# A change to a kernel

A Trainium2 kernel in raw Bass. Each change is traced through the code before it is run; then its result is given, and at the end why.

## The inputs

From the reference program:

~~~python
kernel_name = 'mk_prb_d1_jaxref_r8_62fd6f'
~~~

The reference program's inputs, by name, type and shape:

~~~text
L0_attn_x: float32 [16, 512, 128]
L0_attn_c_attn_w: float32 [384, 128]
L0_attn_c_attn_b: float32 [384]
L0_attn_q2l_w: float32 [32, 8]
L0_attn_q2l_b: float32 [32]
L0_attn_kv2l_w: float32 [32, 8]
L0_attn_kv2l_b: float32 [32]
L0_attn_l2o_w: float32 [8, 32]
L0_attn_l2o_b: float32 [8]
L0_attn_wqk_w: float32 [32, 32]
L0_attn_wqk_b: float32 [32]
L0_attn_cproj_w: float32 [128, 128]
L0_attn_cproj_b: float32 [128]
L0_ffn_sg: float32 [352, 128]
L0_ffn_su: float32 [352, 128]
L0_ffn_sd: float32 [128, 352]
L0_ffn_rg: float32 [7, 352, 128]
L0_ffn_ru: float32 [7, 352, 128]
L0_ffn_rd: float32 [7, 128, 352]
L0_ffn_wr: float32 [7, 128]
L0_ffn_rb: float32 [7]
~~~

## The kernel

This version passes the check below. Parts that the changes do not touch are left out, as marked.

~~~python
from contextlib import ExitStack
import numpy as np
import concourse.bass as bass
from concourse import mybir
F32 = mybir.dt.float32
F32R = mybir.dt.float32r
U32 = mybir.dt.uint32
I32 = mybir.dt.int32
BF16 = mybir.dt.bfloat16
ALU = mybir.AluOpType
ACT = mybir.ActivationFunctionType
X_AXIS = mybir.AxisListType.X
P = 128
B, T, C = 16, 512, 128
NT = T // P
H, HD, LAT = 16, 8, 32
GH = P // LAT
G = H // GH
LT = H * LAT
ROUTED, I = 7, 352
E = ROUTED + 1
CHUNKS = [(0, 128), (128, 128), (256, I - 256)]
EPS = 1e-5
SCALE = float(LAT) ** -0.5
MASKED = -1e30
SUM = HD
PAIRED = 2 * P
UNIT = [(g, i, heads) for g in range(G) for i in range(NT)
        for heads in ([(r, r + 1) for r in range(0, GH, 2)] if (i + 1) * P <= PAIRED else [(r,) for r in range(GH)])]
UNITS = len(UNIT)
LAST_UNIT = {(g, i): u for u, (g, i, _) in enumerate(UNIT)}
HALF_UNITS = UNITS // 2
HG = G // 2
TILES = B * NT
EXPERT_TILES = 2 * TILES + ROUTED - 1
RING = 4
LAGS = 3
TURN_LAG = 3
PROBS = 4
FIRST_PROJECT_STEP = 5
COMBINE_STEP = 20
# ... lines 42 to 54 left out
PLAN, PROJECT = step_plan()
BANK = {"k": 0, "k_turned": 1, "v": 1, "y": 0, "cproj": 1}
def bank_of(what, i):
    return BANK[what] if what in BANK else i % 2
BODY_USES = [use for uses in PLAN.values() for use in uses]
FIRST_USES = [(what, i, 0) for what, i, _ in PROJECT]
def use_before(b, what, i, off):
    bank = bank_of(what, i)
# ... lines 63 to 84 left out
USE_STEP = {(what, i): s for s, uses in PLAN.items() for what, i, _ in uses}
SPLIT_LAG = 3
ROUTE_STEPS = 15
GAP_STEP = 8
TAIL = USE_STEP["cproj", 0] + 2
def score_bank(u):
    return u % 3
assert UNITS % 3 == 0
def on_act(u):
    return u % GH != 0
ACT_TAKES = [u for u in range(UNITS) if on_act(u)]
DVE_TAKES = [u for u in range(UNITS) if not on_act(u)]
class Batch:
    def __init__(self, pair, c):
        self.b, self.pair, self.c = pair * 2 + c, pair, c
        self.known = self.b if isinstance(self.b, int) else None
    def par(self, off=0):
        return (self.c + off) % 2
    def alike(self, off=0):
        return self.pair + (self.c + off) // 2 + 1
    def exists(self, off=0):
        return self.known is None or 0 <= self.known + off < B
    def back(self, step):
        return (0, step) if step >= 0 else (-1, step + UNITS)
def heads_at(step):
    off, u = divmod(step - TURN_LAG - 2, UNITS)
    g, i, _ = UNIT[u]
    return (off, g, i) if LAST_UNIT[g, i] == u else None
def group_end(step):
    h = heads_at(step)
    return (h[0], h[1]) if h and h[2] == NT - 1 else None
def build(nc, x, gate_up, down, attn_w, bd_q, bd_kv, bd_qk, bd_o, cproj, biases, out_bias, router_w, router_b, ranks,
          ident, mask, rot, rot_t, cos, sin, before, token_no, tile_no, tile_start, out):
    xn_dram = nc.dram_tensor("normed_transposed", (B, P, T), F32, kind="Internal").ap()
    x_tiles = x.rearrange("b (t p) c -> p (b t) c", p=P)
    out_tiles = out.rearrange("b (t p) c -> b p t c", p=P)
    normed = nc.dram_tensor("normed", (TILES * P, C), F32, kind="Internal").ap()
    normed_by_batch = normed.rearrange("(b t p) c -> b p t c", p=P, t=NT)
    partial = nc.dram_tensor("partial", (B, P, NT * C), F32, kind="Internal").ap()
    sorted_tokens = nc.dram_tensor("sorted_tokens", (EXPERT_TILES * P, 1), F32, kind="Internal").ap()
    expert_out = nc.dram_tensor("expert_out", (EXPERT_TILES * P, C), F32, kind="Internal").ap()
    with ExitStack() as ctx:
        def sb(name, shape, dt=F32):
            return ctx.enter_context(nc.sbuf_tensor(name, shape, dt))
        def psum(name, shape=(P, 512)):
            return ctx.enter_context(nc.psum_tensor(name, list(shape), F32))
        def sem(name):
            return ctx.enter_context(nc.semaphore(name))
        with ExitStack() as ahead:
            def early(name, shape, dt=F32):
                return ahead.enter_context(nc.sbuf_tensor(name, shape, dt))
# ... lines 136 to 150 left out
            xn = early("xn", [P, 2, NT, C])
            xn_t = early("xn_t", [P, 2, T])
            logits = early("logits", [P, TILES, ROUTED])
            rt = early("rt", [P, 4, TILES, ROUTED])
            tops = early("tops", [P, 8, TILES])
            wr = early("wr", [P, ROUTED])
            rb = early("rb", [P, ROUTED])
            rank = early("rank", [P, ROUTED])
            gate_up_w = early("gate_up_w", [P, 2, E * I])
            down_w = early("down_w", [P, E, len(CHUNKS), C])
            earlier = early("earlier", [P, P])
            ones = early("ones", [P, P])
            tokens = early("tokens", [P, TILES])
            tile_numbers = early("tile_numbers", [1, EXPERT_TILES])
            tile_starts = early("tile_starts", [P, TILES])
            sums = early("sums", [P, 2, TILES, ROUTED])
            places = early("places", [P, TILES, ROUTED])
            starts = early("starts", [P, 5, ROUTED])
            of_tile = early("of_tile", [1, EXPERT_TILES, ROUTED])
            of_tile_sum = early("of_tile_sum", [1, EXPERT_TILES])
            weight_cols_f = early("weight_cols_f", [1, 2, EXPERT_TILES])
            weight_cols = early("weight_cols", [1, 2, EXPERT_TILES], I32)
            place_cols = early("place_cols", [P, RING, 2], U32)
            token_col = early("token_col", [P, RING])
            zero_tokens = early("zero_tokens", [P, EXPERT_TILES])
            token_rows = early("token_rows", [P, 2, P])
            token_of = early("token_of", [P, EXPERT_TILES], U32)
            hidden = early("hidden", [P, 3, T])
            gather_col = early("gather_col", [P, RING], U32)
            gathered = early("gathered", [P, RING, C])
            gathered_t = early("gathered_t", [P, 2, P])
            tile_hidden = early("tile_hidden", [P, 2, len(CHUNKS) * P])
            tile_hidden_t = early("tile_hidden_t", [P, 2, len(CHUNKS), P])
            tile_out = early("tile_out", [P, 2, C])
        q_stack = sb("q_stack", [P, 2, GH, HG, T], F32R)
        k_stack = sb("k_stack", [P, 2, GH, HG, T], F32R)
        k_high = sb("k_high", [P, G, T], F32R)
        k_low = sb("k_low", [P, G, T], F32R)
        q_high = sb("q_high", [P, G, T], F32R)
        q_low = sb("q_low", [P, G, T], F32R)
        probs = sb("probs", [P, PROBS, T])
        probs_t = sb("probs_t", [P, 2, GH, T])
        q_cos = sb("q_cos", [P, 2, T])
        q_sin = sb("q_sin", [P, 2, T])
        q_lat = sb("q_lat", [P, 2, T])
        o_sb = sb("o_sb", [P, 2, T])
        bdqk = sb("bdqk", [P, P])
        cproj_w = sb("cproj_w", [P, C])
        bias_cols = sb("bias_cols", [P, 8])
        identity = sb("identity", [P, P])
        identity_bf = sb("identity_bf", [P, P], BF16)
        mask_bf = sb("mask_bf", [P, P], BF16)
        cos_sb = sb("cos_sb", [P, T])
        sin_sb = sb("sin_sb", [P, T])
        w_q = sb("w_q", [P, LT])
        w_k = sb("w_k", [P, LT])
# ... lines 207 to 209 left out
        w_high = sb("w_high", [P, 3, LT], F32R)
        w_low = sb("w_low", [P, 3, LT], F32R)
        q_col = sb("q_col", [P, G])
        k_col = sb("k_col", [P, G])
        k_col_turned = sb("k_col_turned", [P, G])
        v_col = sb("v_col", [P, G])
        o_col = sb("o_col", [P, 1])
        out_add = sb("out_add", [P, C])
        pair_weight = sb("pair_weight", [P, 2, TILES])
        place = sb("place", [P, 2, TILES], U32)
        carrier = sb("carrier", [1, 2])
        xb = sb("xb", [P, 2, T])
        xb_high = sb("xb_high", [P, 2, T], F32R)
        xb_low = sb("xb_low", [P, 2, T], F32R)
        acc = sb("acc", [P, 2, NT, C])
        weight_now = sb("weight_now", [P, 2, NT])
        place_now = sb("place_now", [P, 2, NT], U32)
        picked = sb("picked", [P, 2, NT, C])
        k_lat = sb("k_lat", [P, T])
        k_sin = sb("k_sin", [P, T])
        values = sb("values", [P, 2, NT * H, LAT])
        neg_max = sb("neg_max", [P, 8, 2])
        o_rec = sb("o_rec", [P, 2, NT, GH])
        y_sb = sb("y_sb", [P, NT, C])
        y_t = sb("y_t", [P, T])
        scores = [psum(f"scores{i}") for i in range(2)]
        turned = [psum(f"turned{i}") for i in range(2)]
        work = [psum(f"work{i}") for i in range(2)]
        o_ps = psum("o_ps")
        down_ps = psum("down_ps")
        consts_in = sem("consts_in")
        weights_in = sem("weights_in")
        down_in = sem("down_in")
        down_halved = sem("down_halved")
        o_col_ready = sem("o_col_ready")
        x_in = [sem(f"x_in{i}") for i in range(4)]
        zeroed = sem("zeroed")
        prep_products = sem("prep_products")
        prep_done = sem("prep_done")
# ... lines 249 to 300 left out
        token_rows_in = sem("token_rows_in")
        tokens_turned = sem("tokens_turned")
        token_of_ready = sem("token_of_ready")
        shared_added = sem("shared_added")
        residual_added = sem("residual_added")
        partial_stored = [sem(f"partial_stored{i}") for i in range(2)]
        gather_col_ready = sem("gather_col_ready")
        tile_in = [sem(f"tile_in{i}") for i in range(RING)]
        tile_turned = sem("tile_turned")
        gathered_t_ready = sem("gathered_t_ready")
        tile_gate_ps = sem("tile_gate_ps")
        tile_up_ps = sem("tile_up_ps")
        tile_tanh = sem("tile_tanh")
        tile_gated = sem("tile_gated")
        tile_hidden_ready = sem("tile_hidden_ready")
        tile_hidden_turned = sem("tile_hidden_turned")
        tile_hidden_t_ready = sem("tile_hidden_t_ready")
        tile_down = sem("tile_down")
        tile_out_ready = sem("tile_out_ready")
# ... lines 320 to 338 left out
        def wait(eng, s, value):
            if not isinstance(value, int) or value > 0:
                eng.wait_ge(s, value)
        def stages(engine, step):
            for i in range(2 * RING):
                step(i, i % RING, i // RING)
            with engine.Fori(2, EXPERT_TILES // RING - 1) as turn:
                for c in range(RING):
                    step(turn * RING + c, c, turn)
            for i in range((EXPERT_TILES // RING - 1) * RING, EXPERT_TILES + LAGS):
                step(i, i % RING, i // RING)
        def lagging(i, ring, turn, lag):
            if isinstance(i, int):
                return (i - lag, (i - lag) % RING, (i - lag) // RING) if 0 <= i - lag < EXPERT_TILES else None
            return i - lag, (ring - lag) % RING, turn + (ring - lag) // RING
        def experts_done(eng):
            for par in range(2):
                wait(eng, tile_stored[par], 16 * (EXPERT_TILES // 2))
        def batches(engine, batch):
            for b in range(2):
                batch(b, b, 0)
            with engine.Fori(1, B // 2) as pair:
                for par in range(2):
                    batch(pair * 2 + par, par, pair)
        def bodies(engine, body):
            body(Batch(0, 0))
            with engine.Fori(0, B // 2 - 1) as pair:
                for c in (1, 2):
                    body(Batch(pair, c))
            body(Batch(0, B - 1))
            body(Batch(0, B))
        def body_steps(n):
            return range(TAIL if n.known == B else UNITS)
        def taken(eng, b, u):
            if u < 0:
                b, u = b - 1, u + UNITS
            if on_act(u):
                wait(eng, taken_act, b * len(ACT_TAKES) + ACT_TAKES.index(u) + 1)
            else:
                wait(eng, taken_dve, b * len(DVE_TAKES) + DVE_TAKES.index(u) + 1)
        def take_probs(eng, copy, done, b, u):
            g, i, heads = UNIT[u]
            quad, n = g * NT + i, P * (i + 1)
            wait(eng, probs_turned, b * UNITS + u + 1)
            wait(eng, pv_done, b * G * NT + quad - 1)
            copy(probs_t[:, quad % 2, heads[0]:heads[-1] + 1, 0:n],
                 turned[u % 2][:, 0:len(heads) * n].rearrange("p (h n) -> p h n", n=n)).then_inc(done, 1)
        def filled(eng, what, i, b):
            s, count = {
                "k": (k_ps, 2 * (b * G + i) + 1), "k_turned": (k_ps, 2 * (b * G + i) + 2), "q": (q_ps, b * G + i + 1),
                "q_wqk": (q_wqk_ps, b * G + i + 1), "v": (v_ps, b + 1), "o_turned": (o_turned_ps, b * G + i + 1), "y": (y_ps, b + 1),
                "cproj": (cproj_done, b + 1)}[what]
            wait(eng, s, count)
            return work[bank_of(what, i)]
        def stacks_copied(eng, b, t):
            wait(eng, stack_in[t // HG], b * STACK_COPIES * 16)
        STACK_COPIES = 2 * GH * 4
        CONST_LOADS = (
# ... lines 397 to 403 left out
        PREP_COLUMNS = 12
        PREP_SPREAD = 15
        PREP_ALL = 16
# ... lines 407 to 416 left out
            def store_xn(b, par, turn):
                rows = normed_by_batch[bass.ds(b, 1)].rearrange("a p t c -> p (a t) c")
                wait(sp, xn_ready, (b + 1) * NT)
                sp.dma_start(rows, xn[:, par]).then_inc(rows_stored[par], 16)
                wait(sp, xn_t_ready, b + 1)
                sp.dma_start(xn_dram[bass.ds(b, 1)].rearrange("a p n -> p (a n)"), xn_t[:, par, :]).then_inc(xn_stored[par], 16)
# ... lines 423 to 428 left out
            def load_shared(b, par, turn):
                src = xn_dram[bass.ds(b, 1)].rearrange("a p n -> p (a n)")
                wait(sp, up_ps, (b - 1) * len(CHUNKS))
                sp.dma_start(xb[:, par, :], src).then_inc(xb_in[par], 16)
            def store_partial(b, par, turn):
                dst = partial[bass.ds(b, 1)].rearrange("a p n -> p (a n)")
                wait(sp, residual_added, b + 1)
                sp.dma_start(dst, acc[:, par].rearrange("p t c -> p (t c)")).then_inc(partial_stored[par], 16)
# ... lines 437 to 449 left out
            def store_tile(i, ring, turn):
                mine = lagging(i, ring, turn, LAGS)
                if mine:
                    i, ring, turn = mine
                    dst = expert_out[bass.ds(i * P, P)]
                    wait(sp, tile_out_ready, i + 1)
                    sp.dma_start(dst, tile_out[:, ring % 2, :]).then_inc(tile_stored[ring % 2], 16)
# ... lines 457 to 460 left out
            def load_xb(n, off):
                src = xn_dram[bass.ds(n.b + off, 1)].rearrange("a p n -> p (a n)")
                wait(sp, k_ps, 2 * (n.b + off - 1) * G)
                sp.dma_start(xb[:, n.par(off), :], src).then_inc(xb_in[n.par(off)], 16)
            def load_acc(n, off):
                src = partial[bass.ds(n.b + off, 1)].rearrange("a p n -> p (a n)")
                if off and n.exists(off - 2):
                    wait(sp, stored[n.par(off)], n.alike(off - 2) * 16)
                sp.dma_start(acc[:, n.par(off)].rearrange("p t c -> p (t c)"), src).then_inc(acc_in[n.par(off)], 16)
            counts = [nc.sync.alloc_register(f"count{i}") for i in range(4)]
            def counted(value, reg):
                if isinstance(value, int):
                    return value
                nc.sync.reg_mov(counts[reg], value)
                return nc.sync.snap(counts[reg])
            def copy_stacks(half, read, split):
                wait(sp, scores_ready, read)
                wait(sp, k_low_ready, split)
                wait(sp, q_low_ready, split)
                for stack, parts in ((q_stack, (q_high, q_high, q_low, q_low)), (k_stack, (k_high, k_low, k_high, k_low))):
                    for r in range(GH):
                        for n, part in enumerate(parts):
                            sp.dma_start(stack[n * LAT:(n + 1) * LAT, half, r].bitcast(F32),
                                         part[r * LAT:(r + 1) * LAT, half * HG:(half + 1) * HG].bitcast(F32)).then_inc(stack_in[half], 16)
            def store_out(n, off):
                dst = out_tiles[bass.ds(n.b + off, 1)].rearrange("a p t c -> p (a t) c")
                wait(sp, attention_added, n.b + off + 1)
                sp.dma_start(dst, acc[:, n.par(off)]).then_inc(stored[n.par(off)], 16)
# ... lines 489 to 511 left out
        def _(pool):
            pool.memset(values[:], 0.0).then_inc(zeroed, 1)
            pool.wait_ge(zeroed, 1)
            pool.memset(values[:, :, :, SUM:SUM + 1], 1.0).then_inc(zeroed, 1)
            pool.memset(zero_tokens[:], 0.0).then_inc(tokens_zeroed, 1)
            pool.memset(carrier[:], 0.0).then_inc(carried, 1)
            pool.memset(tile_hidden[:], 0.0).then_inc(zeroed, 1)
            def carry(count, *waits):
                wait(pool, carried, count + 1)
                for s, value in waits:
                    wait(pool, s, value)
                pool.tensor_tensor(carrier[:, 0:1], carrier[:, 0:1], carrier[:, 1:2], ALU.add).then_inc(carried, 1)
            pool.wait_ge(tokens_zeroed, 1 + 16)
            def scatter(t, ring, turn):
                carry(t, (place_copied, 2 * t + 2))
                for choice in range(2):
                    pool.indirect_dma_start(sorted_tokens, bass.IndirectOffsetOnAxis(ap=place_cols[:, ring, choice:choice + 1], axis=0),
                                            token_col[:, ring:ring + 1], None).then_inc(scattered[ring], 16)
            with pool.Fori(0, TILES // RING) as turn:
                for ring in range(RING):
                    scatter(turn * RING + ring, ring, turn)
            for par in range(2):
                pool.wait_ge(rows_stored[par], 16 * (B // 2))
            def gather(i, ring, turn):
                if isinstance(i, int) and i >= EXPERT_TILES:
                    return
                carry(i + TILES, (gather_col_ready, i + 1), (tile_turned, i - RING + 1))
                pool.indirect_dma_start(gathered[:, ring, :], None, normed,
                                        bass.IndirectOffsetOnAxis(ap=gather_col[:, ring:ring + 1], axis=0)).then_inc(tile_in[ring], 16)
            stages(pool, gather)
            experts_done(pool)
            def tokens_low(n, off):
                par = n.par(off)
                wait(pool, xb_high_ready, n.b + off + 1)
                pool.tensor_tensor(xb_low[:, par, :], xb[:, par, :], xb_high[:, par, :].bitcast(F32), ALU.subtract).then_inc(xb_low_ready, 1)
            def pick(n):
                carry(n.b + TILES + EXPERT_TILES, (now_ready, n.b + 1), (expert_added, n.b * 2 * NT))
                for choice in range(2):
                    for t in range(NT):
                        pool.indirect_dma_start(picked[:, choice, t, :], None, expert_out,
                                                bass.IndirectOffsetOnAxis(ap=place_now[:, choice, t:t + 1], axis=0)).then_inc(picked_in, 16)
            def key_tile(b, t):
                wait(pool, k_parts, 2 * (b * G + t + 1))
                pool.tensor_tensor(k_lat[:], k_lat[:], k_sin[:], ALU.add).then_inc(k_ready, 1)
                wait(pool, k_high_ready, b * G + t + 1)
                pool.tensor_tensor(k_low[:, t, :], k_lat[:], k_high[:, t, :].bitcast(F32), ALU.subtract).then_inc(k_low_ready, 1)
            def query_tile(b, t):
                wait(pool, q_high_ready, b * G + t + 1)
                pool.tensor_tensor(q_low[:, t, :], q_lat[:, t % 2, :], q_high[:, t, :].bitcast(F32), ALU.subtract).then_inc(q_low_ready, 1)
            def split(b):
                for what, t, _ in PROJECT:
                    if what == "q_wqk":
                        query_tile(b, t)
                    elif what == "k_turned":
                        key_tile(b, t)
            def body(n):
                if n.exists(1):
                    tokens_low(n, 1)
                if n.exists():
                    pick(n)
                if n.exists(1):
                    split(n.b + 1)
# ... lines 574 to 577 left out
        def _(act):
            A = nc.scalar
            act.wait_ge(rstd_steps, 1)
            A.activation(spread[:, 1, :], spread[:, 0, :], ACT.Sqrt).then_inc(std_done, 1)
            def take_xn(b, par, turn):
                wait(act, xn_turned, b + 1)
                wait(act, logits_ps, b - 1)
                wait(act, xn_stored[par], turn * 16)
                A.copy(xn_t[:, par, :], work[par][:]).then_inc(xn_t_ready, 1)
            batches(act, take_xn)
            act.wait_ge(route_steps, GAP_STEP)
            A.activation(tops[:, 3, :], tops[:, 2, :], ACT.Exp).then_inc(gap_exp, 1)
            def shared(b, par, turn):
                for k, (_, m) in enumerate(CHUNKS):
                    n = b * len(CHUNKS) + k
                    wait(act, gate_ps, n + 1)
                    wait(act, down_done, n - 2)
                    A.activation(hidden[0:m, k, :], scores[(par * len(CHUNKS) + k) % 2][0:m, :], ACT.Tanh,
                                 scale=0.5).then_inc(tanh_ready, 1)
            batches(act, shared)
            act.wait_ge(prep_done, PREP_ALL)
            for n, w in enumerate((w_k, w_k_turned, w_q)):
                A.copy(w_high[:, n, :], w[:]).then_inc(w_high_ready, 1)
            act.wait_ge(zeroed, 3)
            def tile_stages(i, ring, turn):
                mine = lagging(i, ring, turn, 0)
                if mine:
                    j, c, _ = mine
                    wait(act, tile_turned, j + 1)
                    wait(act, tile_up_ps, j - 1)
                    A.copy(gathered_t[:, c % 2, :], turned[c % 2][:, 0:P]).then_inc(gathered_t_ready, 1)
                mine = lagging(i, ring, turn, 1)
                if mine:
                    j, c, _ = mine
                    wait(act, tile_gate_ps, j + 1)
                    wait(act, tile_hidden_turned, j - 1)
                    A.activation(tile_hidden[:, c % 2, 0:I], scores[c % 2][:, 0:I], ACT.Tanh, scale=0.5).then_inc(tile_tanh, 1)
                mine = lagging(i, ring, turn, 2)
                if mine:
                    j, c, _ = mine
                    wait(act, tile_hidden_turned, j + 1)
                    wait(act, tile_down, j - 1)
                    A.copy(tile_hidden_t[:, c % 2].rearrange("p n t -> p (n t)"), o_ps[:, 0:len(CHUNKS) * P]).then_inc(tile_hidden_t_ready, 1)
                mine = lagging(i, ring, turn, 3)
                if mine:
                    j, c, turn = mine
                    wait(act, tile_down, j + 1)
                    wait(act, tile_stored[c % 2], (turn * (RING // 2) + c // 2) * 16)
                    A.copy(tile_out[:, c % 2, :], down_ps[:, 0:C]).then_inc(tile_out_ready, 1)
            stages(act, tile_stages)
            experts_done(act)
            def tokens_high(n, off):
                wait(act, xb_in[n.par(off)], (B // 2 + n.alike(off)) * 16)
                wait(act, k_ps, 2 * (n.b + off - 1) * G)
                A.copy(xb_high[:, n.par(off), :], xb[:, n.par(off), :]).then_inc(xb_high_ready, 1)
            def split_high(b, what, t):
                lat, high, ready, done = (k_lat, k_high, k_ready, k_high_ready) if what == "k_turned" else (q_lat, q_high, q_ready, q_high_ready)
                wait(act, ready, b * G + t + 1)
                stacks_copied(act, b, t)
                A.copy(high[:, t, :], lat[:] if what == "k_turned" else lat[:, t % 2, :]).then_inc(done, 1)
            def body(n):
                b = n.b
                if n.exists(1):
                    tokens_high(n, 1)
                for s in body_steps(n):
# ... lines 643 to 658 left out
                    if end is not None and n.exists(end[0]):
                        off, g = end
                        wait(act, pv_done, (b + off) * G * NT + NT * (g + 1))
                        wait(act, o_turned_ps, (b + off) * G + g - 1)
                        A.copy(o_sb[:, g % 2, :], o_ps[:]).then_inc(o_taken, 1)
            tokens_high(Batch(0, 0), 0)
            for what, t, _ in PROJECT:
# ... lines 666 to 669 left out
        def _(dve):
            V = nc.vector
# ... lines 672 to 701 left out
            def norm(b, par, turn):
                wait(dve, xn_turned, b - 1)
                wait(dve, rows_stored[par], turn * 16)
                for t in range(NT):
                    tile = bass.ds(b * NT + t, 1)
                    V.tensor_scalar(xn[:, par, t, :], x_all[:, tile, :].rearrange("p a n -> p (a n)"),
                                    mean[:, tile], rstd[:, tile],
                                    ALU.subtract, ALU.mult).then_inc(xn_ready, 1)
            def take_logits(b, par):
                wait(dve, logits_ps, b + 1)
                V.tensor_tensor(logits[:, bass.ds(b * NT, NT), :], turned[par][:, 0:NT * 8].rearrange("p (t e) -> p t e", e=8)[:, :, 0:ROUTED],
                                rb[:].unsqueeze(1).to_broadcast([P, NT, ROUTED]), ALU.add).then_inc(logits_taken, 1)
# ... lines 714 to 722 left out
            def over(a):
                return a.unsqueeze(2).to_broadcast([P, TILES, ROUTED])
            def chained(done, steps):
                for n, step in enumerate(steps):
                    step().then_inc(done, 1)
                    dve.wait_ge(done, n + 1)
# ... lines 729 to 794 left out
            def residual(b, par, turn):
                flat = acc[:, par].rearrange("p t c -> p (t c)")
                wait(dve, down_done, (b + 1) * len(CHUNKS))
                wait(dve, partial_stored[par], turn * 16)
                V.tensor_tensor(flat, (o_ps, down_ps)[par][:], x_all[:, bass.ds(b * NT, NT), :].rearrange("p t c -> p (t c)"),
                                ALU.add).then_inc(shared_added, 1)
                wait(dve, shared_added, b + 1)
                V.tensor_tensor(acc[:, par], acc[:, par], out_add[:].unsqueeze(1).to_broadcast([P, NT, C]),
                                ALU.add).then_inc(residual_added, 1)
            def give_places(b):
                for ring in range(RING):
                    tile = bass.ds(b * NT + ring, 1)
                    wait(dve, scattered[ring], b * 2 * 16)
                    V.tensor_copy(place_cols[:, ring:ring + 1, :].rearrange("p r c -> p c r"), place[:, :, tile]).then_inc(place_copied, 1)
                    V.tensor_copy(token_col[:, ring:ring + 1], tokens[:, tile]).then_inc(place_copied, 1)
            def combine_weights():
# ... lines 811 to 813 left out
                dve.wait_ge(prep_products, 1)
                V.tensor_copy(w_k[:], scores[0][:]).then_inc(prep_done, 1)
                pairs = scores[0][:].rearrange("p (n two) -> p n two", two=2)
                pairs_out = w_k_turned[:].rearrange("p (n two) -> p n two", two=2)
                V.tensor_scalar(pairs_out[:, :, 0:1], pairs[:, :, 1:2], -1.0, None, ALU.mult).then_inc(prep_done, 1)
                V.tensor_copy(pairs_out[:, :, 1:2], pairs[:, :, 0:1]).then_inc(prep_done, 1)
                dve.wait_ge(prep_products, 2)
                V.tensor_copy(w_q[:], scores[1][:]).then_inc(prep_done, 1)
                dve.wait_ge(prep_products, 3)
                V.tensor_copy(w_v_lat[:].rearrange("p g c -> p (g c)"), turned[0][:]).then_inc(prep_done, 1)
                dve.wait_ge(prep_products, 4)
                V.tensor_copy(w_qk_turned[:], turned[1][:, 0:P]).then_inc(prep_done, 1)
                dve.wait_ge(prep_products, 5)
                for n, (col, bias) in enumerate(((q_col, 0), (k_col, 1), (v_col, 3))):
# ... lines 828 to 830 left out
                V.tensor_copy(k_col_turned[:], down_ps[:, 0:G]).then_inc(prep_done, 1)
                V.tensor_copy(w_v[:], work[0][:, 0:C]).then_inc(prep_done, 1)
                V.tensor_scalar(o_col[:], work[1][:, 0:1], bias_cols[:, 4:5], None, ALU.add).then_inc(o_col_ready, 1)
                dve.wait_ge(o_col_ready, 1)
                dve.wait_ge(prep_done, PREP_COLUMNS)
                V.tensor_scalar(o_spread[:], o_spread[:], o_col[:], None, ALU.add).then_inc(prep_done, 1)
                dve.wait_ge(prep_products, 7)
                V.tensor_tensor(out_add[:], turned[0][:, 0:C], out_bias_rows[:], ALU.add).then_inc(prep_done, 1)
                dve.wait_ge(down_in, 16 * len(CHUNKS))
                for n, (_, m) in enumerate(CHUNKS):
                    part = down_w[0:m, :, n, :]
                    V.tensor_scalar(part, part, 0.5, None, ALU.mult).then_inc(down_halved, 1)
            def shared(b, par, turn):
                give_places(b)
                if isinstance(b, int) and b == 0:
                    combine_weights()
                for k, (_, m) in enumerate(CHUNKS):
                    n, bank = b * len(CHUNKS) + k, (par * len(CHUNKS) + k) % 2
                    h = hidden[0:m, k, :]
                    wait(dve, tanh_ready, n + 1)
                    V.scalar_tensor_tensor(h, h, 1.0, scores[bank][0:m, :], ALU.add, ALU.mult).then_inc(tanh_used, 1)
                    wait(dve, tanh_used, n + 1)
                    wait(dve, up_ps, n + 1)
                    V.tensor_tensor(h, h, turned[bank][0:m, :], ALU.mult).then_inc(hidden_ready, 1)
                    if k == 0 and not (isinstance(b, int) and b == 0):
                        residual(b - 1, 1 - par, turn - 1 + par)
            assert RING == NT
            dve.wait_ge(weights_in, 16)
            batches(dve, shared)
            residual(B - 1, 1, B // 2 - 1)
            dve.wait_ge(w_high_ready, 3)
            for n, w in enumerate((w_k, w_k_turned, w_q)):
                V.tensor_tensor(w_low[:, n, :], w[:], w_high[:, n, :].bitcast(F32), ALU.subtract).then_inc(w_low_ready, 1)
            dve.wait_ge(tokens_turned, 1)
            V.tensor_copy(token_of[:], work[0][:, 0:EXPERT_TILES]).then_inc(token_of_ready, 1)
            dve.wait_ge(token_of_ready, 1)
            def gather_cols(mine):
                j, c, turn = mine
                wait(dve, tile_in[c], turn * 16)
                V.tensor_copy(gather_col[:, c:c + 1], token_of[:, bass.ds(j, 1)]).then_inc(gather_col_ready, 1)
            def tile_stages(i, ring, turn):
                mine = lagging(i, ring, turn, -3)
                if mine:
                    gather_cols(mine)
                mine = lagging(i, ring, turn, 1)
                if mine:
                    j, c, _ = mine
                    h = tile_hidden[:, c % 2, 0:I]
                    wait(dve, tile_tanh, j + 1)
                    V.scalar_tensor_tensor(h, h, 1.0, scores[c % 2][:, 0:I], ALU.add, ALU.mult).then_inc(tile_gated, 1)
                    wait(dve, tile_gated, j + 1)
                    wait(dve, tile_up_ps, j + 1)
                    V.tensor_tensor(h, h, work[c % 2][:, 0:I], ALU.mult).then_inc(tile_hidden_ready, 1)
            for j in range(3):
                gather_cols((j, j, 0))
# ... lines 886 to 909 left out
            def take_output(n, off, g):
                b = n.b + off
                o = filled(dve, "o_turned", g, b)[:].rearrange("p (t h l) -> p t h l", t=NT, h=GH)
                V.reciprocal(o_rec[:, g % 2].unsqueeze(3), o[:, :, :, SUM:SUM + 1]).then_inc(o_rec_ready, 1)
                wait(dve, o_rec_ready, b * G + g + 1)
                if g == 0:
                    wait(dve, y_ps, b)
                V.tensor_tensor(y_sb[:, :, g * GH * HD:(g + 1) * GH * HD].rearrange("p t (h d) -> p t h d", h=GH),
                                o[:, :, :, 0:HD], o_rec[:, g % 2].unsqueeze(3).to_broadcast([P, NT, GH, HD]),
                                ALU.mult).then_inc(y_parts, 1)
            def body(n):
                b = n.b
                if n.exists():
                    wait(dve, picked_in, b * 2 * NT * 16)
                    wait(dve, expert_added, b * 2 * NT)
                    V.tensor_copy(weight_now[:], pair_weight[:, :, bass.ds(b * NT, NT)]).then_inc(weight_ready, 1)
                    V.tensor_copy(place_now[:], place[:, :, bass.ds(b * NT, NT)]).then_inc(now_ready, 1)
                for s in body_steps(n):
                    for what, i, off in PLAN.get(s - 1, ()):
# ... lines 929 to 968 left out
        def _(pe):
            M = nc.tensor
            pe.wait_ge(consts_in, 16 * len(CONST_LOADS))
            def turn_xn(b, par):
                wait(pe, xn_ready, (b + 1) * NT)
                wait(pe, xn_t_ready, b - 1)
                for t in range(NT):
                    last = M.transpose(work[par][:, t * P:(t + 1) * P], xn[:, par, t, :], identity[:])
                last.then_inc(xn_turned, 1)
            def route(b, par):
                wait(pe, xn_t_ready, b + 1)
                wait(pe, logits_taken, b - 1)
                for t in range(NT):
                    last = M.matmul(turned[par][:, t * 8:t * 8 + ROUTED], xn_t[:, par, t * P:(t + 1) * P], wr[:], start=True, stop=True)
                last.then_inc(logits_ps, 1)
# ... lines 984 to 995 left out
            pe.wait_ge(logits_taken, B)
            M.matmul(scores[0][:], attn_rows[:, 1, :], bdkv[:], start=True, stop=True).then_inc(prep_products, 1)
            M.matmul(scores[1][:], attn_rows[:, 0, :], bdq[:], start=True, stop=True).then_inc(prep_products, 1)
            for g in range(G):
                last = M.matmul(turned[0][:, g * C:(g + 1) * C], bdkv[:, g * P:(g + 1) * P], attn_rows[:, 2, :], start=True, stop=True)
            last.then_inc(prep_products, 1)
            M.matmul(turned[1][:, 0:P], rot_sb[:], bdqk[:], start=True, stop=True).then_inc(prep_products, 1)
            for n, (bd, bias) in enumerate(((bdq, 5), (bdkv, 6), (bdkv, 7))):
                for g in range(G):
# ... lines 1005 to 1009 left out
            M.matmul(work[0][:, 0:TILES * ROUTED], earlier[:], both, start=True, stop=True)
            M.matmul(work[1][:, 0:TILES * ROUTED], ones[:], both, start=True, stop=True).then_inc(counted_ps, 1)
            pe.wait_ge(prep_done, PREP_COLUMNS)
            M.matmul(down_ps[:, 0:G], rot_t_sb[:], k_col[:], start=True, stop=True)
# ... lines 1014 to 1018 left out
            pe.wait_ge(prep_done, PREP_SPREAD)
            M.matmul(turned[0][:, 0:C], o_spread[:], cproj_w[:], start=True, stop=True).then_inc(prep_products, 1)
            pe.wait_ge(prep_done, PREP_ALL)
            pe.wait_ge(weights_in, 16)
            pe.wait_ge(down_halved, len(CHUNKS))
            def shared_down(b, par, k):
                n, m = b * len(CHUNKS) + k, CHUNKS[k][1]
                wait(pe, hidden_ready, n + 1)
                if k == 0:
                    wait(pe, shared_added, b - 1)
                for t in range(NT):
                    last = M.matmul((o_ps, down_ps)[par][:, t * C:(t + 1) * C], hidden[0:m, k, t * P:(t + 1) * P], down_w[0:m, ROUTED, k, :],
                                    start=(k == 0 and t == 0), stop=(k == len(CHUNKS) - 1), skip_group_check=True)
                last.then_inc(down_done, 1)
            def shared(b, par, turn):
                wait(pe, xb_in[par], 16 * (turn + 1))
                for k, (first, m) in enumerate(CHUNKS):
                    n, bank = b * len(CHUNKS) + k, (par * len(CHUNKS) + k) % 2
                    cols = slice(ROUTED * I + first, ROUTED * I + first + m)
                    wait(pe, tanh_used, n - 1)
                    M.matmul(scores[bank][0:m, :], gate_up_w[:, 0, cols], xb[:, par, :], start=True, stop=True).then_inc(gate_ps, 1)
                    wait(pe, hidden_ready, n - 1)
                    M.matmul(turned[bank][0:m, :], gate_up_w[:, 1, cols], xb[:, par, :], start=True, stop=True).then_inc(up_ps, 1)
                    if k > 0:
                        shared_down(b, par, k - 1)
                    elif not (isinstance(b, int) and b == 0):
                        shared_down(b - 1, 1 - par, len(CHUNKS) - 1)
            batches(pe, shared)
            shared_down(B - 1, 1, len(CHUNKS) - 1)
            pe.wait_ge(token_rows_in, 32)
            M.transpose(work[0][:, 0:P], token_rows[:, 0, :], identity[:])
            M.transpose(work[0][:, P:EXPERT_TILES], token_rows[0:EXPERT_TILES - P, 1, :],
                        identity[0:EXPERT_TILES - P, 0:EXPERT_TILES - P]).then_inc(tokens_turned, 1)
            pe.wait_ge(shared_added, B)
            pe.wait_ge(token_of_ready, 1)
            down_flat = down_w[:].rearrange("p e n c -> p (e n c)")
            def expert_at(which, j):
                return pe.value_load(weight_cols[0:1, which, bass.ds(j, 1)], min_val=0, max_val=(ROUTED - 1) * (I, len(CHUNKS) * C)[which])
            def tile_stages(i, ring, turn):
                hidden_tile, out_tile = lagging(i, ring, turn, 1), lagging(i, ring, turn, 3)
                if hidden_tile:
                    gate_up_at = expert_at(0, hidden_tile[0])
                if out_tile:
                    down_at = expert_at(1, out_tile[0])
                mine = lagging(i, ring, turn, 0)
                if mine:
                    j, c, turn = mine
                    wait(pe, tile_in[c], 16 * (turn + 1))
                    wait(pe, gathered_t_ready, j - 1)
                    M.transpose(turned[c % 2][:, 0:P], gathered[:, c, :], identity[:]).then_inc(tile_turned, 1)
                if hidden_tile:
                    j, c, _ = hidden_tile
                    wait(pe, gathered_t_ready, j + 1)
                    wait(pe, tile_gated, j - 1)
                    M.matmul(scores[c % 2][:, 0:I], gathered_t[:, c % 2, :], gate_up_w[:, 0, bass.ds(gate_up_at, I)],
                             start=True, stop=True).then_inc(tile_gate_ps, 1)
                    wait(pe, tile_hidden_ready, j - 1)
                    M.matmul(work[c % 2][:, 0:I], gathered_t[:, c % 2, :], gate_up_w[:, 1, bass.ds(gate_up_at, I)],
                             start=True, stop=True).then_inc(tile_up_ps, 1)
                mine = lagging(i, ring, turn, 2)
                if mine:
                    j, c, _ = mine
                    wait(pe, tile_hidden_ready, j + 1)
                    wait(pe, tile_hidden_t_ready, j)
                    for n in range(len(CHUNKS)):
                        last = M.transpose(o_ps[:, n * P:(n + 1) * P], tile_hidden[:, c % 2, n * P:(n + 1) * P], identity[:])
                    last.then_inc(tile_hidden_turned, 1)
                if out_tile:
# ... lines 1087 to 1096 left out
            pe.wait_ge(w_low_ready, 3)
            def bank(n, known, what, i, off):
                before = use_before(known, what, i, off)
                if before is not None:
                    w, j, o = before
                    b = n.b + o
                    s, count = {
                        "k": (k_parts, 2 * (b * G + j) + 1), "k_turned": (k_parts, 2 * (b * G + j) + 2),
                        "q": (q_parts, 2 * (b * G + j) + 2), "q_wqk": (q_ready, b * G + j + 1), "v": (values_ready, b + 1),
                        "o_turned": (y_parts, b * G + j + 1), "y": (y_t_ready, b + 1),
                        "cproj": (attention_added, b + 1)}[w]
                    wait(pe, s, count)
                return work[bank_of(what, i)]
            def project(n, known, what, i, off):
# ... lines 1111 to 1115 left out
                if what in ("k", "k_turned", "q"):
# ... lines 1117 to 1119 left out
                    M.matmul(out_ps[:], high, xb_low[:, par, :], start=False, stop=False)
                    M.matmul(out_ps[:], low, xb_high[:, par, :], start=False, stop=True).then_inc(q_ps if what == "q" else k_ps, 1)
                elif what == "q_wqk":
                    wait(pe, q_parts, 2 * (b * G + i + 1))
                    M.matmul(out_ps[:], bdqk[:], q_cos[:, i % 2, :], start=True, stop=False)
                    M.matmul(out_ps[:], w_qk_turned[:], q_sin[:, i % 2, :], start=False, stop=True).then_inc(q_wqk_ps, 1)
                elif what == "v":
                    for t in range(NT):
# ... lines 1128 to 1143 left out
            def turn(b, u):
                _, i, heads = UNIT[u]
                wait(pe, probs_ready, b * UNITS + u + 1)
                taken(pe, b, u - 2)
                for k in range(len(heads)):
                    for j in range(i + 1):
                        to, at = (k * (i + 1) + j) * P, k * PAIRED + j * P
                        last = M.transpose(turned[u % 2][:, to:to + P], probs[:, u % PROBS, at:at + P], identity[:])
                last.then_inc(probs_turned, 1)
# ... lines 1153 to 1205 left out
def _blocks(a, n):
    out = np.zeros((a.shape[0] * n, a.shape[1] * n), a.dtype)
    for i in range(n):
        out[i * a.shape[0]:(i + 1) * a.shape[0], i * a.shape[1]:(i + 1) * a.shape[1]] = a
    return out
def _column(a, n):
    return np.tile(np.asarray(a), n).reshape(-1, 1)
def _tables():
# ... lines 1214 to 1220 left out
    return {"ident": np.eye(P, dtype=np.float32), "mask": mask, "rot": rot, "rot_t": np.ascontiguousarray(rot.T),
# ... lines 1222 to 1225 left out
            "cos": np.tile(np.cos(angles), (GH, 1)), "sin": np.tile(np.sin(angles), (GH, 1)), "ranks": ranks}
def kernel(**inputs):
# ... lines 1228 to 1250 left out
    aps = {n: nc.dram_tensor(f"in_{n}", v.shape, mybir.dt.from_np(v.dtype), kind="ExternalInput").ap() for n, v in arrays.items()}
    out = nc.dram_tensor("out", (B, T, C), F32, kind="ExternalOutput").ap()
# ... lines 1253 to 1256 left out
~~~

## The check

Each version is built for the chip and then run in the instruction-level simulator with its race detector on. The run must end, and the outputs must be finite and agree with the reference within bounds. A version can fail by a data race, a semaphore race, a deadlock, NaN or inf, wrong values, a read of memory that it has not written, or a refusal by the build. The simulator fills memory that was never written with NaN and refuses most reads of bytes that still belong to an earlier tile. The race detector takes semaphore waits and drains, with what follows from them, as order. Queue order serves between TensorE's matmuls and transposes, except in the row-tile case below; on another engine it does not order a compute instruction's write after an earlier compute instruction's read, whatever the distance. It also counts as data races, when nothing orders them, two engines on one PSUM bank and 32-partition quadrant, reads included; two matmuls from different row tiles of one tiling mode into one bank and quadrant; and two Pool instructions in which different Q7 cores both read or both write the same 16 partitions, the cores being counted from each operand's start partition. A wait on an engine's compute instruction covers its earlier compute instructions. Most reads of SBUF or PSUM bytes last written under another tensor's name are refused, padding included.

## Change 1, to the kernel above

~~~diff
--- before.py
+++ after.py
@@ -157,6 +157,7 @@
             rb = early("rb", [P, ROUTED])
             rank = early("rank", [P, ROUTED])
             gate_up_w = early("gate_up_w", [P, 2, E * I])
+            gate_up_high = early("gate_up_high", [P, 2, ROUTED * I], F32R)
             down_w = early("down_w", [P, E, len(CHUNKS), C])
             earlier = early("earlier", [P, P])
             ones = early("ones", [P, P])
@@ -178,7 +179,8 @@
             hidden = early("hidden", [P, 3, T])
             gather_col = early("gather_col", [P, RING], U32)
             gathered = early("gathered", [P, RING, C])
-            gathered_t = early("gathered_t", [P, 2, P])
+            gathered_high = early("gathered_high", [P, 2, P], F32R)
+            gathered_low = early("gathered_low", [P, 2, P], F32R)
             tile_hidden = early("tile_hidden", [P, 2, len(CHUNKS) * P])
             tile_hidden_t = early("tile_hidden_t", [P, 2, len(CHUNKS), P])
             tile_out = early("tile_out", [P, 2, C])
@@ -307,7 +309,9 @@
         gather_col_ready = sem("gather_col_ready")
         tile_in = [sem(f"tile_in{i}") for i in range(RING)]
         tile_turned = sem("tile_turned")
-        gathered_t_ready = sem("gathered_t_ready")
+        gate_up_split = sem("gate_up_split")
+        gathered_high_ready = sem("gathered_high_ready")
+        gathered_low_ready = sem("gathered_low_ready")
         tile_gate_ps = sem("tile_gate_ps")
         tile_up_ps = sem("tile_up_ps")
         tile_tanh = sem("tile_tanh")
@@ -521,6 +525,10 @@
                 for s, value in waits:
                     wait(pool, s, value)
                 pool.tensor_tensor(carrier[:, 0:1], carrier[:, 0:1], carrier[:, 1:2], ALU.add).then_inc(carried, 1)
+            pool.wait_ge(gate_up_split, 2)
+            for which in range(2):
+                w = gate_up_w[:, which, 0:ROUTED * I]
+                pool.tensor_tensor(w.bitcast(F32R), w, gate_up_high[:, which, :].bitcast(F32), ALU.subtract).then_inc(gate_up_split, 1)
             pool.wait_ge(tokens_zeroed, 1 + 16)
             def scatter(t, ring, turn):
                 carry(t, (place_copied, 2 * t + 2))
@@ -587,6 +595,9 @@
             batches(act, take_xn)
             act.wait_ge(route_steps, GAP_STEP)
             A.activation(tops[:, 3, :], tops[:, 2, :], ACT.Exp).then_inc(gap_exp, 1)
+            act.wait_ge(weights_in, 16)
+            for which in range(2):
+                A.copy(gate_up_high[:, which, :], gate_up_w[:, which, 0:ROUTED * I]).then_inc(gate_up_split, 1)
             def shared(b, par, turn):
                 for k, (_, m) in enumerate(CHUNKS):
                     n = b * len(CHUNKS) + k
@@ -605,7 +616,7 @@
                     j, c, _ = mine
                     wait(act, tile_turned, j + 1)
                     wait(act, tile_up_ps, j - 1)
-                    A.copy(gathered_t[:, c % 2, :], turned[c % 2][:, 0:P]).then_inc(gathered_t_ready, 1)
+                    A.copy(gathered_high[:, c % 2, :], turned[c % 2][:, 0:P]).then_inc(gathered_high_ready, 1)
                 mine = lagging(i, ring, turn, 1)
                 if mine:
                     j, c, _ = mine
@@ -872,6 +883,12 @@
                 mine = lagging(i, ring, turn, -3)
                 if mine:
                     gather_cols(mine)
+                mine = lagging(i, ring, turn, 0)
+                if mine:
+                    j, c, _ = mine
+                    wait(dve, gathered_high_ready, j + 1)
+                    V.tensor_tensor(gathered_low[:, c % 2, :], turned[c % 2][:, 0:P], gathered_high[:, c % 2, :].bitcast(F32),
+                                    ALU.subtract).then_inc(gathered_low_ready, 1)
                 mine = lagging(i, ring, turn, 1)
                 if mine:
                     j, c, _ = mine
@@ -1051,6 +1068,8 @@
                         identity[0:EXPERT_TILES - P, 0:EXPERT_TILES - P]).then_inc(tokens_turned, 1)
             pe.wait_ge(shared_added, B)
             pe.wait_ge(token_of_ready, 1)
+            gate_up_low = gate_up_w[:].bitcast(F32R)
+            pe.wait_ge(gate_up_split, 4)
             down_flat = down_w[:].rearrange("p e n c -> p (e n c)")
             def expert_at(which, j):
                 return pe.value_load(weight_cols[0:1, which, bass.ds(j, 1)], min_val=0, max_val=(ROUTED - 1) * (I, len(CHUNKS) * C)[which])
@@ -1064,17 +1083,19 @@
                 if mine:
                     j, c, turn = mine
                     wait(pe, tile_in[c], 16 * (turn + 1))
-                    wait(pe, gathered_t_ready, j - 1)
+                    wait(pe, gathered_low_ready, j - 1)
                     M.transpose(turned[c % 2][:, 0:P], gathered[:, c, :], identity[:]).then_inc(tile_turned, 1)
                 if hidden_tile:
                     j, c, _ = hidden_tile
-                    wait(pe, gathered_t_ready, j + 1)
+                    wait(pe, gathered_low_ready, j + 1)
                     wait(pe, tile_gated, j - 1)
-                    M.matmul(scores[c % 2][:, 0:I], gathered_t[:, c % 2, :], gate_up_w[:, 0, bass.ds(gate_up_at, I)],
-                             start=True, stop=True).then_inc(tile_gate_ps, 1)
-                    wait(pe, tile_hidden_ready, j - 1)
-                    M.matmul(work[c % 2][:, 0:I], gathered_t[:, c % 2, :], gate_up_w[:, 1, bass.ds(gate_up_at, I)],
-                             start=True, stop=True).then_inc(tile_up_ps, 1)
+                    for which, bank, done in ((0, scores[c % 2], tile_gate_ps), (1, work[c % 2], tile_up_ps)):
+                        if which:
+                            wait(pe, tile_hidden_ready, j - 1)
+                        w_high, w_low = gate_up_high[:, which, bass.ds(gate_up_at, I)], gate_up_low[:, which, bass.ds(gate_up_at, I)]
+                        M.matmul(bank[:, 0:I], gathered_high[:, c % 2, :], w_high, start=True, stop=False)
+                        M.matmul(bank[:, 0:I], gathered_high[:, c % 2, :], w_low, start=False, stop=False)
+                        M.matmul(bank[:, 0:I], gathered_low[:, c % 2, :], w_high, start=False, stop=True).then_inc(done, 1)
                 mine = lagging(i, ring, turn, 2)
                 if mine:
                     j, c, _ = mine
~~~

### Trace

1. Hunks in order.
- SBUF: new early `gate_up_high` [P, 2, ROUTED*I] F32R.
- SBUF: `gathered_t` [P, 2, P] becomes `gathered_high` and `gathered_low`, both F32R.
- Semaphores: `gathered_t_ready` goes; `gate_up_split`, `gathered_high_ready` and `gathered_low_ready` come.
- Pool: two in-place subtracts on `gate_up_w`.
- ACT: two copies into `gate_up_high`; the turned copy now writes `gathered_high`.
- DVE: a lag-0 subtract into `gathered_low` from `turned[c % 2]`.
- PE: a wait for `gate_up_split` 4; three matmuls per product instead of one, in `scores[c % 2]` and `work[c % 2]`.

2. `gate_up_split`. ACT increments twice after `act.wait_ge(weights_in, 16)`. Pool waits for 2 before its own two increments, so only ACT can meet that wait. PE waits for 4, which needs all of them. There is no semaphore ambiguity.

3. Does Pool's in-place write cross a reader? Pool writes columns 0 to 2463 of each half of `gate_up_w`. ACT's reads of them precede its increments. The shared expert on PE reads from `ROUTED * I + first`, column 2464 up, which is disjoint. The routed matmuls come after `pe.wait_ge(gate_up_split, 4)`. Each Q7 core works on its own 16 partitions of all operands. This closes.

4. Ring of two for `turned`, with j = 0, 1, 2. Transpose 0 fills bank 0; ACT copies high 0; DVE waits for `gathered_high_ready` 1 and writes low 0. Transpose 2 into bank 0 waits for `gathered_low_ready` 1, so both readers of tile 0 are finished, DVE's being transitively after ACT's. ACT and DVE cannot meet on a bank: ACT's next copy uses the other one, and ACT's copy 2 waits for transpose 2. A middle trip, j = 70, waits for 69, covering tile 68, and the last, j = 133, waits for 132, covering tile 131.

5. Reuse of the split operands. ACT's high copy j waits for `tile_up_ps` j-1, meaning the matmuls of j-2 finished. DVE's low write j follows high j, hence those matmuls too. The three matmuls use start only on the first and stop on the last, in a bank of their own; 352 columns is 1408 bytes, within 2048. `tile_gated` and `tile_hidden_ready` still guard the banks. The products close. No waiting cycle appears: DVE lag 0 needs ACT lag 0, which needs PE lag 0, whose older needs belong to earlier trips.

6. SBUF placement. The `early` tensors live in `ahead`, which closes before `q_stack`. Their bytes are therefore given again to the later tensors. Which later tensors are used while early ones live? In order, the attention-only ones are `q_stack` and `k_stack` 2 × 32768, four split tensors 4 × 8192, `probs` 8192, `probs_t` 16384, and `q_cos`, `q_sin`, `q_lat`, `o_sb` 4 × 4096. The sum is 65536 + 32768 + 8192 + 16384 + 16384 = 139264 bytes. After that come `bdqk`, `cproj_w`, `bias_cols`, `identity`, the masks, `cos_sb`, `sin_sb`, `w_q` and `w_k`. PE and DVE use several of these in the early phase, for example `identity[:]` in `turn_xn`.

7. How high does the early region reach? Printed tensors before the change:
- `xn`, `xn_t`, `logits`, `rt`, `tops`, `wr`, `rb`, `rank`: 4096 + 4096 + 1792 + 7168 + 2048 + 84 = 19284.
- `gate_up_w` 22528 and `down_w` 12288: 54100.
- `earlier` through `starts`: 7588, giving 61688.
- `of_tile` through `weight_cols`: 6432, giving 68120.
- `place_cols` through `token_of`: 2144, giving 70264.
- `hidden` through `tile_out`: 16400, giving 86664.

The change adds 19712 for `gate_up_high` and 1024 net for the split: 20736, making 107400.

8. Lines 136 to 150 are left out, but they precede `xn` and must hold names used later and not printed elsewhere. `x_all` is indexed as [P, TILES, C], 64 × 128 × 4 = 32768 bytes. That alone gives 140168, already 904 above 139264. `attn_rows` (1536), `bdq` and `bdkv` (4096), `rot_sb` and `rot_t_sb` (1024), `out_bias_rows` and `o_spread` (1024), and `spread` (1024) are also used without a printed declaration; the three hidden later lines can hold only a few names, such as `w_k_turned` and the value weights. With these the region ends near 148872. The old end, near 128136, was below 139264; the new one is about 9600 above. Exact padding is unseen, but the crossing does not depend on it.

9. Could the later tensors sit clear of the early ones instead? The later ones alone come to roughly 208 KiB with `values`, the weights and `xb`, and the Trainium skill puts the usable partition at about that. Disjoint placement has no room, so the overlap follows. Nor does the later set grow, so the build's space is not exceeded by it.

10. What collides? On these figures `tile_hidden` spans about 141704 to 144776. `cos_sb` and `sin_sb` span 141344 to 145440. `gathered_low` reaches into `identity`, which begins at 140320, and `tile_out` falls on `w_k`. Pool issues `pool.memset(tile_hidden[:], 0.0)` at the start, with only a wait on its own `zeroed`. The constant tables must arrive by DMA; their list is left out, but PE alone is seen waiting for `consts_in`. Nothing printed orders the DMA writes with that memset. Later `gathered_low` is written on DVE while PE keeps reading `identity` for transposes of neighbouring tiles, where nothing orders tile j's write against transpose j+1.

11. The new arithmetic and its handshakes hold. The deciding fault is layout: early buffers pushed past the attention-only span onto constants in simultaneous use. The unordered memset against table loads comes at the start, so a data race is met first. Stale reads under another name, and wrong values from a damaged identity, would follow. The forecast is a data race, with a read refused for another tensor's bytes as the next possibility.

Verdict before the run: it fails with a data race (chance of passing: 8 in 100).

### Result

The version failed with a data race.

~~~text
RaceCondition: Single-core race (core 0)
WRITE(w_k) without proper synchronization with prior op WRITE(tile_hidden) which is Pool instruction #9, but this WRITE is only synchronized with Pool instructions through #7.
Prior Instruction I-654 :  PL Memset out=[dt.float32@tile_hidden_set:[[768, 128], [1, 768]]] mode=Const constant=0  update:S[zeroed]++1
Current Instruction I-3676 : DVE TensorCopy wait:S[prep_products]>=1 out=[dt.float32@w_k_set:[[512, 128], [1, 512]]] in=[dt.float32@scores0_set:[[512, 128], [1, 512]]]  update:S[prep_done]++1
~~~

## Trying a fix

Steps 8 and 10 found this overlap. I-654 clears `tile_hidden`; I-3676 fills `w_k` (147488 to 149536) with Pool known only through #7, so early buffers end before 156704. The 20480 bytes of `xb_high`, `xb_low`, `picked`, `k_lat`, `k_sin`, `y_sb`, `y_t`, placed before `bdqk`, cover that.

~~~diff
--- before.py
+++ after.py
@@ -197,4 +197,11 @@
         q_lat = sb("q_lat", [P, 2, T])
         o_sb = sb("o_sb", [P, 2, T])
+        xb_high = sb("xb_high", [P, 2, T], F32R)
+        xb_low = sb("xb_low", [P, 2, T], F32R)
+        picked = sb("picked", [P, 2, NT, C])
+        k_lat = sb("k_lat", [P, T])
+        k_sin = sb("k_sin", [P, T])
+        y_sb = sb("y_sb", [P, NT, C])
+        y_t = sb("y_t", [P, T])
         bdqk = sb("bdqk", [P, P])
         cproj_w = sb("cproj_w", [P, C])
@@ -222,17 +229,10 @@
         carrier = sb("carrier", [1, 2])
         xb = sb("xb", [P, 2, T])
-        xb_high = sb("xb_high", [P, 2, T], F32R)
-        xb_low = sb("xb_low", [P, 2, T], F32R)
         acc = sb("acc", [P, 2, NT, C])
         weight_now = sb("weight_now", [P, 2, NT])
         place_now = sb("place_now", [P, 2, NT], U32)
-        picked = sb("picked", [P, 2, NT, C])
-        k_lat = sb("k_lat", [P, T])
-        k_sin = sb("k_sin", [P, T])
         values = sb("values", [P, 2, NT * H, LAT])
         neg_max = sb("neg_max", [P, 8, 2])
         o_rec = sb("o_rec", [P, 2, NT, GH])
-        y_sb = sb("y_sb", [P, NT, C])
-        y_t = sb("y_t", [P, T])
         scores = [psum(f"scores{i}") for i in range(2)]
         turned = [psum(f"turned{i}") for i in range(2)]
~~~

The constants now begin at 159744, above the highest early end of 156704 that the message allows, and the space total stays the same. The moved tensors are written only after `experts_done`, directly on ACT and Pool and likely through their semaphores on DVE, so the new aliases are ordered. The remaining risks are an early use in a left-out line and a fault in the new arithmetic that the overlap hid; neither shows in the printed lines. Chance of passing: 84 in 100.

The patched version passed the check.

The pass confirms that the new order of declarations cures the overlap; the patched version was not run on a chip. The patch adds no wait and gives up no part of the change. "Steps 8 and 10 found this overlap" is too wide: step 10 puts `tile_out`, not `tile_hidden`, on `w_k`. The bound 156704 follows from the overlap and the sizes, not from "#7". The DVE order in the forecast was guessed, since part of the DVE code is left out.

## Why change 1 failed

The rule comes from the code and the message: bytes of freed `early` names may be given to a later tensor only where its uses are ordered with those of the early tensors on the same bytes, and neither overwrites a value that the other still needs. Before the change the early region ended below `bdqk`, inside the attention-only block. No chip was run, but by the code one would be harmed too: `hidden` or `gathered` reach into `identity`, which PE transposes still read.

The trace in hindsight. Steps 6 to 8 decided it: early growth past the attention-only block onto live constants.

False numbers, recounted from the reported overlap with declaration order kept:
- Step 8, "ends near 148872" and "about 9600 above": the end exceeds 151584, over 12320 above.
- Step 8, "The old end, near 128136": it exceeds 130848, though it is below 139264 as the step says.
- Step 10, "about 141704 to 144776": `tile_hidden` starts above 144416.
- Step 10, "`gathered_low` reaches into `identity`": it starts above 143392, past identity's end at 140832; `hidden` or `gathered` reach it instead.
- Step 10, "`tile_out` falls on `w_k`": it starts above 150560; `tile_hidden` does.

The reported pair is memset against `w_k`, where step 10 expected table loads. Step 8 estimated lines left out. The pass of the patched version shows no reported fault left in the new arithmetic and handshakes; step 11's stale reads and damaged identity go with the move.

To carry over. When a change enlarges tensors whose bytes are later reused, add up where the early region ends and check which later-declared tensors are already written or read while the early ones live.
